# A change to a kernel

A Trainium2 kernel in raw Bass. Each change is traced through the code before it is run; then its result is given, and at the end why.

## The inputs

From the reference program:

~~~python
kernel_name = 'mk_xattn_ffn_d2_seqx_r8_df4a0a'
~~~

The reference program's inputs, by name, type and shape:

~~~text
x: float32 [64, 64, 128]
ctx_768: float32 [64, 64, 96]
mask_BxS_bf1: bool [64, 64]
mask_BxS2_bf1: bool [64, 64]
L0_xattn_Wq: float32 [128, 128]
L0_xattn_Wk: float32 [96, 128]
L0_xattn_Wv: float32 [96, 128]
L0_xattn_W_film_in: float32 [128, 256]
L0_xattn_b_film_in: float32 [256]
L0_xattn_W_film_out: float32 [128, 256]
L0_xattn_b_film_out: float32 [256]
L0_xattn_g_norm_in: float32 [128]
L0_xattn_b_norm_in: float32 [128]
L0_xattn_g_norm_out: float32 [128]
L0_xattn_b_norm_out: float32 [128]
L0_xattn_g_ffn: float32 [128]
L0_xattn_b_ffn: float32 [128]
L0_xattn_W1: float32 [128, 512]
L0_xattn_b1: float32 [512]
L0_xattn_W2: float32 [512, 128]
L0_xattn_b2: float32 [128]
L0_xattn_log_dt: float32 [128]
L0_xattn_A_re: float32 [128, 64]
L0_xattn_A_im: float32 [128, 64]
L0_xattn_C_re: float32 [128, 64]
L0_xattn_C_im: float32 [128, 64]
L0_xattn_D_skip: float32 [128]
L0_xattn_mod_gate: float32 []
L0_ffn_rw1: float32 [128, 512]
L0_ffn_rb1: float32 [512]
L0_ffn_rw2: float32 [512, 8]
L0_ffn_rb2: float32 [8]
L0_ffn_ew1: float32 [8, 128, 512]
L0_ffn_eb1: float32 [8, 512]
L0_ffn_ew2: float32 [8, 512, 128]
L0_ffn_eb2: float32 [8, 128]
L1_xattn_Wq: float32 [128, 128]
L1_xattn_bq: float32 [128]
L1_xattn_Wk: float32 [96, 128]
L1_xattn_bk: float32 [128]
L1_xattn_Wv: float32 [96, 128]
L1_xattn_bv: float32 [128]
L1_xattn_Wo: float32 [128, 128]
L1_xattn_bo: float32 [128]
L1_xattn_scale: float32 [1]
L1_ffn_Wg: float32 [8, 128]
L1_ffn_W1: float32 [8, 256, 128]
L1_ffn_b1: float32 [8, 256]
L1_ffn_A1: float32 [8, 16, 128]
L1_ffn_B1: float32 [8, 256, 16]
L1_ffn_W2: float32 [8, 128, 256]
L1_ffn_b2: float32 [8, 128]
L1_ffn_A2: float32 [8, 16, 256]
L1_ffn_B2: float32 [8, 128, 16]
L1_ffn_W3: float32 [8, 256, 128]
L1_ffn_b3: float32 [8, 256]
L1_ffn_A3: float32 [8, 16, 128]
L1_ffn_B3: float32 [8, 256, 16]
~~~

## The kernel

This version passes the check below. Parts that the changes do not touch are left out, as marked.

~~~python
from contextlib import ExitStack
import numpy as np
import concourse.bass as bass
from concourse import mybir
F32 = mybir.dt.float32
U8 = mybir.dt.uint8
I32 = mybir.dt.int32
U32 = mybir.dt.uint32
F32R = mybir.dt.float32r
ALU = mybir.AluOpType
ACT = mybir.ActivationFunctionType
AX = mybir.AxisListType
P = 128
B, T, D = 64, 64, 128
DC = 96
NT = B * T // P
TB = 4
NBLK = NT // TB
H0, DH0 = 4, 32
H1, DH1 = 16, 8
KTOP = 32
NS = 64
HID = 512
NE = 8
# ... lines 25 to 29 left out
TAKEN = -3e38
# ... lines 31 to 40 left out
class Steps:
    def __init__(self, eng, sem):
        self.eng, self.sem, self.n = eng, sem, 0
    def did(self, ins):
        ins.then_inc(self.sem, 1)
        self.n += 1
    def wait(self):
        self.eng.wait_ge(self.sem, self.n)
    def then(self, ins):
        self.did(ins)
        self.wait()
    def passed(self):
        self.eng.sem_inc(self.sem, 1)
        self.n += 1
        self.wait()
    def clear(self):
# ... lines 57 to 62 stand in the diff
        self.own, self.before = [], []
    def sb(self, name, shape, dt=F32, ctx=None):
        return (ctx or self.ctx).enter_context(self.nc.sbuf_tensor(name, shape, dt))
    def ps(self, name, shape, ctx, dt=F32):
        return ctx.enter_context(self.nc.psum_tensor(name, shape, dt))
    def sem(self, name):
        self.own.append(self.nc.alloc_semaphore(name=name))
        return self.own[-1]
    def end_phase(self):
        for h in self.own:
# ... lines 73 to 75 left out
        self.own, self.before = [], self.own
class Tile:
    def __init__(self, t, k, j, fixed):
        self.t, self.k, self.j, self.fixed = t, k, j, fixed
    def by(self, d):
        q = self.j + d
        return Tile(self.t + d, self.k + q // 2, q % 2, self.fixed)
    def real(self):
        return not self.fixed or 0 <= self.t < NT
def sweep(eng, slot, first, lo, hi, last):
    for t in range(first, lo):
        slot(Tile(t, t // 2, t % 2, True))
    with eng.Fori(0, (hi - lo) // 2) as i:
# ... lines 89 to 94 stand in the diff
        eng.wait_ge(sem, n)
def wide(ap, shape):
    return ap.to_broadcast(shape)
def block_statistics(dve, step, src, w):
    for k in range(TB):
        step.did(dve.bn_stats(w["st"][:, k, :], src[:, k, :]))
    step.wait()
# ... lines 102 to 104 left out
def inverse_root(pool, step, w, done):
# ... lines 106 to 115 left out
    m.then_inc(done, 1)
def normalise_block(dve, out, src, w):
    for k in range(TB):
        m = dve.tensor_scalar(out[:, k, :], src[:, k, :], w["mv"][:, k, 0:1], w["rstd"][:, k:k + 1], ALU.subtract, ALU.mult)
    return m
def setup(nc, C, A, G):
    with ExitStack() as ctx:
        vrow = C.sb("vrow", [NVEC, D], ctx=ctx)
        mk8 = C.sb("mk8", [P, NT, T], U8, ctx)
        tm8 = C.sb("tm8", [NT, P], U8, ctx)
# ... lines 126 to 132 stand in the diff
        big = C.sb("big", [P, 8, 2, NS], ctx=ctx)
        ctm = C.sb("ctm", [P, 2, 8, NS], ctx=ctx)
        kpad = C.sb("kpad", [P, P], ctx=ctx)
        st = C.sb("st", [P, NT, 6], ctx=ctx)
        w = {n: C.sb("w_" + n, [P, NT] + k, ctx=ctx) for n, k in (("mv", [2]), ("v", []), ("a", []), ("rstd", []))}
        shift = C.sb("shift", [P, NT], ctx=ctx)
# ... lines 139 to 147 stand in the diff
            def _(sp):
                xv = A["x"].rearrange("(n b) t d -> (b t) n d", b=2)
                for k in range(4):
                    sp.dma_start(G.X[:, 8 * k:8 * k + 8, :], xv[:, 8 * k:8 * k + 8, :]).then_inc(x_loaded[k], 16)
# ... lines 152 to 160 stand in the diff
                    sp.dma_start(mk8[T * b2:T * b2 + T, :, :], src).then_inc(s["masks"], 16)
# ... lines 162 to 168 stand in the diff
                sp.wait_ge(s["kpad"], 1)
                sp.dma_start(G.kd, kpad[:]).then_inc(s["kd"], 16)
                sp.wait_ge(s["kd"], 16)
            @block.gpsimd
            def _(pool):
                pool.memset(G.ident[:], 0.0).then_inc(s["zero"], 1)
                pool.memset(G.triu[:], 1.0).then_inc(s["zero"], 1)
                pool.memset(G.ones[:], 1.0).then_inc(s["zero"], 1)
                pool.memset(G.onesrow[:], 1.0).then_inc(s["zero"], 1)
                pool.wait_ge(s["zero"], 4)
                pool.affine_select(out=G.ident[:], in_=G.ident[:], compare_op=ALU.not_equal, fill=1.0,
                                   base=0, pattern=[[-1, P]], channel_multiplier=1).then_inc(s["ident"], 1)
                pool.affine_select(out=G.triu[:], in_=G.triu[:], compare_op=ALU.is_gt, fill=0.0,
                                   base=0, pattern=[[1, P]], channel_multiplier=-1).then_inc(s["ident"], 1)
                for e in range(NE):
                    pool.memset(G.iota8[:, e:e + 1], float(e - NE)).then_inc(s["ident"], 1)
                pool.memset(kpad[:, 0:T], 0.0).then_inc(s["ident"], 1)
                step = Steps(pool, s["step"])
                pool.wait_ge(s["var"], 1)
                inverse_root(pool, step, w, s["root"])
                pool.wait_ge(s["root"], 1)
                step.then(pool.tensor_tensor(shift[:], w["mv"][:, :, 0], w["rstd"][:], ALU.mult))
                pool.tensor_scalar(shift[:], shift[:], -1.0, None, ALU.mult).then_inc(s["shift"], 1)
                var2 = w2["mv"][:, :, 1]
                step.then(pool.tensor_tensor(var2, w["rstd"][:], w["rstd"][:], ALU.mult))
                step.then(pool.tensor_tensor(var2, var2, w["mv"][:, :, 1], ALU.mult))
                inverse_root(pool, step, w2, s["root"])
                pool.wait_ge(s["masks"], 48)
# ... lines 197 to 209 stand in the diff
                pe.wait_ge(s["vec"], 16 * len(VEC))
# ... lines 211 to 216 stand in the diff
                act.dma_start(kin[:, 1, :], A["L0_xattn_A_im"]).then_inc(s["kin"], 16)
                act.dma_start(kin[:, 2, :], A["L0_xattn_C_re"]).then_inc(s["kin"], 16)
                act.dma_start(kin[:, 3, :], A["L0_xattn_C_im"]).then_inc(s["kin"], 16)
                for name, (at, n) in VEC.items():
                    src = A[name]
                    if len(src.shape) == 1:
                        src = src.rearrange("(c p) -> c p", p=D)
                    else:
                        src = src.rearrange("e (c p) -> (e c) p", p=D)
                    act.dma_start(vrow[at:at + n, :], src).then_inc(s["vec"], 16)
                act.preload_act_table(ACT.Exp)
                act.wait_ge(s["vec_ps"], 1)
                act.activation(G.vec[:], psv[:, 0:NVEC], ACT.Copy).then_inc(s["vec_sb"], 1)
                act.wait_ge(s["vec_sb"], 1)
                at = VEC["L0_xattn_log_dt"][0]
                act.activation(G.dt[:], G.vec[:, at:at + 1], ACT.Exp).then_inc(s["exp"], 1)
                act.wait_ge(s["args"], 1)
                act.activation(kt[:, 3, :], kt[:, 0, :], ACT.Exp).then_inc(s["exp"], 1)
                act.wait_ge(s["args"], 2)
                act.activation(kt[:, 4:6, :], kt[:, 4:6, :], ACT.Sin).then_inc(s["trig"], 1)
                act.wait_ge(s["shift"], 1)
                for t in range(NT):
                    act.activation(G.XT[:, t, :], G.X[:, t, :], ACT.Identity, scale=w["rstd"][:, t:t + 1],
# ... lines 240 to 245 stand in the diff
                for k in range(4):
                    dve.wait_ge(x_loaded[k], 16)
                    for t in range(8 * k, 8 * k + 8):
                        step.did(dve.bn_stats(st[:, t, :], G.X[:, t, :]))
                step.wait()
                for t in range(NT):
                    m = dve.bn_aggr(w["mv"][:, t, :], st[:, t, :])
                m.then_inc(s["var"], 1)
                TT, TS = dve.tensor_tensor, dve.tensor_scalar
                dve.wait_ge(s["kin"], 64)
                dve.wait_ge(s["exp"], 1)
                TS(kt[:, 0, :], kin[:, 0, :], G.dt[:, 0:1], None, ALU.mult).then_inc(s["args"], 1)
# ... lines 258 to 268 left out
                TS(kt[:, 4:6, :], kt[:, 4:6, :], float(np.float32(3.1415925)), float(np.float32(-3.1415925)),
                   ALU.min, ALU.max).then_inc(s["args"], 1)
                dve.wait_ge(s["exp"], 2)
                dve.wait_ge(s["trig"], 1)
# ... lines 273 to 316 left out
                dve.wait_ge(s["ident"], 11)
                for a in range(8):
                    u = wide(zU[:, a:a + 1, :, :], [P, 8, 2, NS])
                    step.then(TT(big[:], zV[:], u, ALU.mult))
                    step.then(dve.tensor_reduce(kpad[:, T + 8 * a:T + 8 * a + 8],
                                                big[:].rearrange("p b c n -> p b (c n)"), AX.X, ALU.add))
                at = VEC["L0_xattn_D_skip"][0]
                TT(kpad[:, T:T + 1], kpad[:, T:T + 1], G.vec[:, at:at + 1], ALU.add).then_inc(s["kpad"], 1)
                dve.wait_ge(s["kpad"], 1)
def first_attention(nc, C, A, G):
    scale = 1.0 / float(np.sqrt(DH0).astype(np.float32))
# ... lines 328 to 354 stand in the diff
                    return ctx_v[bass.ds(t * P, P), :]
                def slot(x):
                    a, c = x.by(3), x.by(-1)
                    if a.real():
                        after(sp, s["turned"], a.t - 1)
                        sp.dma_start(cs[a.j][:], rows(a.t)).then_inc(loaded[a.j], 16)
# ... lines 361 to 375 stand in the diff
                        after(pool, s["attn_turned"], m.t - 1)
                        step.did(pool.tensor_tensor(pr[m.j][:, 0:2, :], pr[m.j][:, 0:2, :], pr[m.j][:, 2:4, :], ALU.add))
                        step.wait()
                        pool.tensor_tensor(at[m.j][:, 0:T], pr[m.j][:, 0, :], pr[m.j][:, 1, :], ALU.add).then_inc(s["attn"], 1)
                    if x.real():
# ... lines 381 to 424 stand in the diff
                        pe.wait_ge(again[j], (vec.k + 1) * 16)
                        pe.matmul(psb[j][0:DC, P:2 * P], cb[j][:], abd[j][:], start=True, stop=True).then_inc(s["u"], 1)
                    if qk.real():
                        j = qk.j
                        pe.wait_ge(s["turned_sb"], qk.t + 1)
                        pe.matmul(psa[j][:, 256:384], G.wq[:], xf[j][:], start=True, stop=True)
                        pe.matmul(psa[j][:, 384:512], G.wk[:], cf[j][:], start=True, stop=True).then_inc(s["qk"], 1)
                    if score.real():
                        j = score.j
                        pe.wait_ge(s["qk_sb"], score.t + 1)
                        after(pe, s["scores_sb"], score.t - 1)
                        for b2 in range(2):
# ... lines 437 to 450 stand in the diff
                copy = lambda out, in_: act.activation(out, in_, ACT.Copy)
                def slot(x):
                    turn, qk, attn, vec, film = (x.by(d) for d in (3, 2, -1, -2, -3))
                    if turn.real():
                        j = turn.j
                        act.wait_ge(s["turned"], turn.t + 1)
                        after(act, s["ctx_kept"], turn.t - 1)
                        copy(xf[j][:], psa[j][:, 0:P])
# ... lines 459 to 465 stand in the diff
                    if qk.real():
                        j = qk.j
                        act.wait_ge(s["qk"], qk.t + 1)
                        after(act, s["scores"], qk.t - 1)
                        copy(qt[j][:], psa[j][:, 256:384])
                        for h in range(H0):
                            rows = slice(DH0 * h, DH0 * h + DH0)
                            m = copy(kb[j][rows, :, h, :], psa[j][rows, 384:512].rearrange("p (b g) -> p b g", b=2))
                        m.then_inc(s["qk_sb"], 1)
                    if film.real():
                        act.wait_ge(s["film"], film.t + 1)
# ... lines 477 to 528 stand in the diff
    with ExitStack() as ctx:
        toe = [C.sb(f"toe{j}", [P, CH, P], ctx=ctx) for j in range(2)]
        psy = [C.ps(f"psy{j}", [P, CH, NT], ctx) for j in range(2)]
        ym = [C.sb(f"ym{j}", [P, NT, CH], ctx=ctx) for j in range(2)]
        yn = [C.sb(f"yn{j}", [P, NT, CH], ctx=ctx) for j in range(2)]
        flip = C.sb("flip", [P, P], ctx=ctx)
        psr = [C.ps(f"psr{j}", [P, TB, D], ctx) for j in range(2)]
        s = {n: C.sem("conv_" + n) for n in ("zero", "flip", "y", "y_film", "y_sum", "step", "rev", "rev_sb")}
        loaded = [C.sem(f"conv_toeplitz_loaded{j}") for j in range(2)]
        with nc.Block() as block:
            @block.sync
            def _(sp):
                sp.wait_ge(s["zero"], 2)
                for g in range(NG):
# ... lines 543 to 545 left out
                    for b2 in range(2):
                        src = bass.AP(G.kd.tensor, g * (CH * P) + 1, [[1, T], [P, CH], [1, T]])
                        sp.dma_start(toe[j][T * b2:T * b2 + T, :, T * b2:T * b2 + T], src).then_inc(loaded[j], 16)
            @block.gpsimd
            def _(pool):
# ... lines 551 to 558 left out
                for j in range(2):
                    pool.memset(toe[j][:], 0.0).then_inc(s["zero"], 1)
                with pool.Fori(0, NG // 2) as i:
                    for j in range(2):
# ... lines 563 to 565 left out
                        pool.tensor_tensor(yn[j][:], ym[j][:], G.FO[:, :, bass.ds(g * CH + D, CH)], ALU.add).then_inc(s["step"], 1)
                        pool.wait_ge(s["step"], g + 1)
                        pool.tensor_tensor(G.XT[:, :, ch], G.XT[:, :, ch], yn[j][:], ALU.add).then_inc(s["y_sum"], 1)
                pool.wait_ge(s["y_sum"], NG + 2)
            @block.tensor
            def _(pe):
                pe.wait_ge(s["flip"], 3)
                with pe.Fori(0, NBLK // 2) as i:
                    for j in range(2):
                        b = i * 2 + j
                        pe.wait_ge(s["rev_sb"], b + 1)
                        pe.matmul(psr[j][:], flip[:], G.XM[:, bass.ds(b * TB, TB), :], start=True, stop=True).then_inc(s["rev"], 1)
# ... lines 578 to 588 left out
            def _(act):
                act.sem_inc(s["rev_sb"], 2)
                act.preload_act_table(ACT.Copy)
                with act.Fori(0, NBLK // 2) as i:
                    for j in range(2):
                        b = i * 2 + j
                        act.wait_ge(s["rev"], b + 1)
                        act.activation(G.XM[:, bass.ds(b * TB, TB), :], psr[j][:], ACT.Copy).then_inc(s["rev_sb"], 1)
            @block.vector
            def _(dve):
                dve.sem_inc(s["y_film"], 2)
                with dve.Fori(0, NG // 2) as i:
                    for j in range(2):
# ... lines 602 to 604 left out
                        dve.tensor_tensor(ym[j][:], psy[j][:].rearrange("p c b -> p b c"),
                                          G.FO[:, :, bass.ds(g * CH, CH)], ALU.mult).then_inc(s["y_film"], 1)
def fold_weights(C, A, G, ctx):
    NC = HE // P
    def two(name, shape):
        return [C.sb(f"fold_{name}{j}", shape, ctx=ctx) for j in range(2)]
# ... lines 611 to 617 left out
    psb = C.ps("fold_psb", [P, 512], ctx)
    psb2 = C.ps("fold_psb2", [P, 512], ctx)
    s = {n: C.sem("fold_" + n) for n in ("bt", "bt_sb", "w", "w_sb")}
    loaded = [C.sem(f"fold_loaded{j}") for j in range(2)]
# ... lines 622 to 662 left out
def turn_rows(nc, C, A, G, tag, gather=False):
    with ExitStack() as ctx:
        def two(name, shape):
            return [C.sb(f"{tag}{name}{j}", shape, ctx=ctx) for j in range(2)]
        xs = two("xs", [P, TB, D])
# ... lines 668 to 770 left out
def first_mlp_and_router(nc, C, A, G, clear, load):
    gv, bv = VEC["L0_xattn_g_ffn"][0], VEC["L0_xattn_b_ffn"][0]
    b1, rb1 = VEC["L0_xattn_b1"][0], VEC["L0_ffn_rb1"][0]
    NH = HID // P
    with ExitStack() as ctx:
        def two(name, shape):
            return [C.sb(f"{name}{j}", shape, ctx=ctx) for j in range(2)]
# ... lines 778 to 780 left out
        xs, xf, xf1 = two("mlp_xs", [P, TB, D]), two("mlp_xf", [D, TB * P]), two("rt_xf", [D, TB * P])
        hs, rs = two("mlp_hs", [P, NH, TB * P]), two("rt_rs", [P, NH, TB * P])
# ... lines 783 to 800 left out
        var, root = ([C.sem(f"mlp_{n}{q}") for q in range(3)] for n in ("var", "root"))
# ... lines 802 to 804 left out
        with nc.Block() as block:
# ... lines 806 to 908 left out
            def _(dve):
                step = Steps(dve, s["dve"])
                dve.wait_ge(s["weights"], 8 * 16)
                for t in range(-2, NBLK + 2):
                    close, last = t - 1, t - 2
# ... lines 914 to 948 left out
                src, k = 0, 1
                while k < NT:
                    dve.tensor_copy(run[1 - src][:, 0:k, :], run[src][:, 0:k, :])
                    step.then(dve.tensor_tensor(run[1 - src][:, k:NT, :], run[src][:, k:NT, :], run[src][:, 0:NT - k, :], ALU.add))
                    src, k = 1 - src, 2 * k
# ... lines 954 to 964 left out
                slot, keep = w["m"][:, 0, :], w["m"][:, 1, :]
# ... lines 966 to 978 left out
def prepare_biases(C, A, tag, name, ctx):
    gs = C.sb(tag + "gs", [P, NBLK, TB, 32], ctx=ctx)
    bd = C.sb(tag + "bd", [P, TB, D], ctx=ctx)
    zero, loaded = C.sem(tag + "zero"), C.sem(tag + "loaded")
    def clear(pool):
        pool.memset(bd[:], 0.0).then_inc(zero, 1)
        pool.memset(gs[:], 0.0).then_inc(zero, 1)
# ... lines 986 to 991 left out
def add_gated_biases(nc, C, G, tag, memory, beside=None):
# ... lines 993 to 1036 left out
def first_experts(nc, C, A, G):
    eb1 = VEC["L0_ffn_eb1"][0]
    S = CAP // P
    with ExitStack() as ctx:
# ... lines 1041 to 1057 left out
        with nc.Block() as block:
# ... lines 1059 to 1076 left out
            def _(pe):
                def turn(e):
# ... lines 1079 to 1117 left out
                    dve.tensor_copy(xt[e % 2][:], pst[:]).then_inc(s["turned_sb"], 1)
# ... lines 1119 to 1121 left out
def second_attention(nc, C, A, G):
    bqi, bki, bvi = (VEC["L1_xattn_" + n][0] for n in ("bq", "bk", "bv"))
    HG = 4
    W = 2 * (DH1 + 1)
    with ExitStack() as ctx:
        def two(name, shape):
            return [C.sb(f"a1_{name}{j}", shape, ctx=ctx) for j in range(2)]
        wq, wk, wv, wo = (C.sb("a1_w" + n, [k, D], ctx=ctx) for n, k in (("q", D), ("k", DC), ("v", DC), ("o", D)))
# ... lines 1130 to 1136 left out
        mx, dd, pp = two("mx", [P, H1]), two("dd", [P, H1, T]), two("pp", [P, H1, T])
# ... lines 1138 to 1140 left out
        pss = [C.ps(f"a1_pss{h}", [P, 2, 512], ctx) for h in range(2)]
# ... lines 1142 to 1146 left out
        with nc.Block() as block:
            SWEEP = (-2, 3, 29, NT + 1)
# ... lines 1149 to 1155 left out
            def _(pool):
# ... lines 1157 to 1171 left out
                pool.sem_inc(s["zero"], 1)
                def slot(x):
                    g = x.by(1)
                    if g.real():
                        after(pool, s["v"], g.t - 1)
                        pool.tensor_copy(c2[g.j][:], G.ctxT[:, bass.ds(g.t * P, P)]).then_inc(s["c2"], 1)
                sweep(pool, slot, *SWEEP)
            @block.tensor
            def _(pe):
                pe.wait_ge(s["weights"], 96)
                def scores(g, half):
# ... lines 1183 to 1194 left out
                def slot(x):
# ... lines 1196 to 1232 left out
            def _(act):
# ... lines 1234 to 1236 left out
                ident = ACT.Identity
                def exp(x, half):
# ... lines 1239 to 1242 left out
                def slot(x):
                    a, g, c = x.by(2), x.by(1), x.by(-1)
                    exp(x, 1)
                    if c.real():
                        act.wait_ge(s["o_turned"], c.t + 1)
                        act.activation(of[c.j][:], pso[:, 384:512], ident, bias=G.vec[:, bvi:bvi + 1]).then_inc(s["of"], 1)
                    if g.real():
                        act.wait_ge(s["v"], g.t + 1)
                    if a.real():
                        act.wait_ge(s["qk"], a.t + 1)
                        act.activation(qt[a.j][:], psx[:, 0:P], ident, scale=sca[:, 0:1], bias=bqs[:, 0:1])
                        k = psx[:, P:2 * P].rearrange("p (b k) -> p b k", b=2)
                        for h in range(HG):
                            m = act.activation(kb[a.j][:, :, h, :], k, ident, scale=m4[:, h:h + 1], bias=bk4[:, h:h + 1])
                        m.then_inc(s["qk_sb"], 1)
                    if g.real():
                        v = psx[:, 2 * P:3 * P].rearrange("p (k c d) -> p k c d", c=2, d=DH1)
                        for b in range(2):
                            for odd in range(2):
                                m = act.activation(vb[g.j][T * odd:T * odd + T, b, :, odd, 0:DH1],
                                                   v[T * b:T * b + T, :, odd, :], ACT.Copy)
                        m.then_inc(s["v_sb"], 1)
                    if x.real():
                        for half in range(2):
                            act.wait_ge(s["turned"], x.t * 2 + half + 1)
                            act.activation(pt[x.j][:, 4 * half:4 * half + 4, :], psp[half][:], ACT.Copy).then_inc(s["turned_sb"], 1)
                    exp(g, 0)
                sweep(act, slot, *SWEEP)
            @block.vector
            def _(dve):
# ... lines 1273 to 1277 left out
                dve.sem_inc(s["ready"], 1)
                step.then(dve.tensor_tensor(G.X[:], G.X[:], wide(bo[:].unsqueeze(1), [P, NT, D]), ALU.add))
                step.clear()
                def centre(g, half):
# ... lines 1282 to 1285 left out
                    src = pss[half][:, :, 0:HG * T].rearrange("p g (h k) -> p g h k", h=HG)
# ... lines 1287 to 1290 left out
                    dve.tensor_tensor(out, src, wide(m.unsqueeze(3), [P, 2, HG, T]), ALU.subtract).then_inc(s["scores_sb"], 1)
                def slot(x):
                    g, c = x.by(1), x.by(-1)
                    if c.real():
                        dve.wait_ge(s["o"], c.t + 1)
                        o = pso[:, 0:2 * W * (H1 // 2)].rearrange("p (k b c d) -> p b k c d", b=2, c=2, d=DH1 + 1)
                        r = rc[c.j][:].rearrange("p (k c) -> p k c", c=2)
                        y = oo[c.j][:].rearrange("p (k c) d -> p k c d", c=2)
                        for b in range(2):
                            rows = slice(T * b, T * b + T)
                            step.did(dve.reciprocal(r[rows], o[rows, b, :, :, DH1]))
                        step.wait()
                        for b in range(2):
                            rows = slice(T * b, T * b + T)
                            m = dve.tensor_tensor(y[rows], o[rows, b, :, :, 0:DH1], wide(r[rows].unsqueeze(3), [T, H1 // 2, 2, DH1]), ALU.mult)
                        m.then_inc(s["o_sb"], 1)
                    centre(g, 0)
                    if c.real():
                        dve.wait_ge(s["y"], c.t + 1)
                        row = G.X[:, c.t, :]
                        dve.tensor_tensor(row, row, pso[:, 384:512], ALU.add).then_inc(s["x"], 1)
                    centre(g, 1)
                    if g.real() or c.real():
                        step.clear()
                sweep(dve, slot, *SWEEP)
def second_router(nc, C, A, G, clear, load):
    with ExitStack() as ctx:
# ... lines 1318 to 1321 left out
        psw = C.ps("g1_psw", [P, NE], ctx)
# ... lines 1323 to 1356 left out
def second_experts(nc, C, A, G):
    b1i, b3i = VEC["L1_ffn_b1"][0], VEC["L1_ffn_b3"][0]
    NC = HE // P
    with ExitStack() as ctx:
        def two(name, shape, dt=F32):
            return [C.sb(f"e1_{name}{j}", shape, dt, ctx=ctx) for j in range(2)]
# ... lines 1363 to 1372 left out
        with nc.Block() as block:
# ... lines 1374 to 1393 left out
            def _(pe):
# ... lines 1395 to 1402 left out
                def slot(e, b, n, j):
                    if isinstance(b, int) and b == 0:
                        pe.wait_ge(s["w_low"], e + 1)
                    if e == 0:
                        pe.wait_ge(s["x_low"], b + 1)
                    x, xl = (m[:, bass.ds(b * TB * P, TB * P)] for m in (XH, XL))
                    for c in range(NC):
                        for m in range(2):
                            after(pe, hh_sb[c], n)
                            pe.matmul(psh[m][c][:], wh[e % 2][:, m, c, :], x, start=True, stop=False)
                            pe.matmul(psh[m][c][:], wh[e % 2][:, m, c, :], xl, start=False, stop=False)
                            pe.matmul(psh[m][c][:], wl[e % 2][:, m, c, :], x, start=False, stop=True).then_inc(h_ps[m][c], 1)
                    if isinstance(b, int) and b == 0:
                        if e > 0:
                            product(e - 1, n - 1, 1 - j)
                    else:
                        product(e, n - 1, 1 - j)
# ... lines 1420 to 1422 left out
            def _(act):
                act.preload_act_table(ACT.Silu)
                def slot(e, b, n, j):
                    for c in range(NC):
                        k = b1i + NC * e + c
                        act.wait_ge(h_ps[0][c], n + 1)
                        act.activation(sg[j][:, c, :], psh[0][c][:], ACT.Silu, bias=G.vec[:, k:k + 1]).then_inc(silu[c], 1)
# ... lines 1430 to 1440 left out
            def _(dve):
                def cut(e):
                    dve.tensor_copy(wh[e % 2][:], G.w13[:, e, :, :, :]).then_inc(s["w_high"], 1)
                def take(e, b, n, j):
# ... lines 1445 to 1447 left out
                    for k in range(TB):
                        row = G.X[:, bass.ds(b * TB + k, 1), :].rearrange("p a d -> p (a d)")
# ... lines 1450 to 1452 left out
                def slot(e, b, n, j):
                    for c in range(NC):
                        k = b3i + NC * e + c
                        dve.wait_ge(h_ps[1][c], n + 1)
                        dve.wait_ge(silu[c], n + 1)
                        dve.scalar_tensor_tensor(hh[j][:, c, :], psh[1][c][:], G.vec[:, k:k + 1], sg[j][:, c, :],
                                                 ALU.add, ALU.mult).then_inc(hh_sb[c], 1)
                    if isinstance(b, int) and b == 0:
                        if e > 0:
                            take(e - 1, NBLK - 1, n - 1, 1 - j)
                    else:
                        take(e, b - 1, n - 1, 1 - j)
# ... lines 1465 to 1471 left out
def program(nc, A, out, last=99):
    with ExitStack() as ctx:
        C, G = Chip(nc, ctx), Globals()
        G.kd = nc.dram_tensor("s4d_kernel", (D, P), F32, kind="Internal").ap()
        G.slots_in = nc.dram_tensor("slots_in", (NE * CAP + 2 * B * T, D), F32, kind="Internal").ap()
        G.slots_out = nc.dram_tensor("slots_out", (NE * CAP, D), F32, kind="Internal").ap()
        G.out = out
        G.X = C.sb("X", [P, NT, D])
        G.XT = C.sb("XT", [P, NT, D])
        G.ctxT = C.sb("ctxT", [DC, B * T])
        G.ident = C.sb("ident", [P, P])
        G.triu = C.sb("triu", [P, P])
        G.ones = C.sb("ones", [P, P])
        G.onesrow = C.sb("onesrow", [1, P])
        G.iota8 = C.sb("iota8", [P, NE])
        G.vec = C.sb("vec", [P, NVEC])
        G.tmask = C.sb("tmask", [P, NT])
        G.mg = C.sb("mg", [P, 1])
        G.dt = C.sb("dt", [P, 1])
        G.rstd2 = C.sb("rstd2", [P, NT])
        with ExitStack() as early:
            G.XM = C.sb("XM", [P, NT, D], ctx=early)
            G.FO = C.sb("FO", [P, NT, 256], ctx=early)
            G.pen = C.sb("pen", [P, NT, T], ctx=early)
            G.gin = C.sb("gin", [P, D], ctx=early)
            G.bin = C.sb("bin", [P, D], ctx=early)
# ... lines 1498 to 1505 stand in the diff
                first_attention(nc, C, A, G)
                C.end_phase()
            if last >= 2:
                convolution(nc, C, A, G)
                C.end_phase()
        with ExitStack() as late:
# ... lines 1512 to 1518 left out
            if last >= 3:
                with ExitStack() as ctx2:
                    memory, clear, load = prepare_biases(C, A, "gb0_", "L0_ffn_eb2", ctx2)
# ... lines 1522 to 1533 left out
            if last >= 8:
                turn_rows(nc, C, A, G, "turn3_")
                C.end_phase()
                with ExitStack() as ctx2:
                    memory, clear, load = prepare_biases(C, A, "gb1_", "L1_ffn_b2", ctx2)
# ... lines 1539 to 1546 left out
def kernel(**inputs):
# ... lines 1548 to 1550 left out
    arrays, args = {}, {}
    for name, a in inputs.items():
        a = np.ascontiguousarray(a)
        arrays[f"in_{name}"] = a
        args[name] = nc.dram_tensor(f"in_{name}", a.shape, mybir.dt.from_np(a.dtype), kind="ExternalInput").ap()
# ... lines 1556 to 1559 left out
~~~

## The check

Each version is built for the chip and then run in the instruction-level simulator with its race detector on. The run must end, and the outputs must be finite and agree with the reference within bounds. A version can fail by a data race, a semaphore race, a deadlock, NaN or inf, wrong values, a read of memory that it has not written, or a refusal by the build. The simulator fills memory that was never written with NaN and refuses most reads of bytes that still belong to an earlier tile.

## Change 1, to the kernel above

~~~diff
--- before.py
+++ after.py
@@ -57,6 +57,15 @@
         self.wait()
         self.eng.sem_clear(self.sem)
         self.n = 0
+class Marks:
+    def __init__(self, eng, sem):
+        self.eng, self.sem, self.n = eng, sem, 0
+    def did(self, ins):
+        ins.then_inc(self.sem, 1)
+        self.n += 1
+        return self.n
+    def wait(self, n):
+        self.eng.wait_ge(self.sem, n)
 class Chip:
     def __init__(self, nc, ctx):
         self.nc, self.ctx = nc, ctx
@@ -89,6 +98,9 @@
         for q in range(2):
             slot(Tile(i * 2 + (lo + q), i + (lo + q) // 2, (lo + q) % 2, False))
     for t in range(hi, last):
+        slot(Tile(t, t // 2, t % 2, True))
+def march(slot, first, last):
+    for t in range(first, last):
         slot(Tile(t, t // 2, t % 2, True))
 def after(eng, sem, n):
     if not isinstance(n, int) or n > 0:
@@ -126,7 +138,8 @@
         tmf = C.sb("tmf", [NT, P], ctx=ctx)
         kin = C.sb("kin", [P, 4, NS], ctx=ctx)
         film0 = C.sb("film0", [P, 512], ctx=ctx)
-        frow0 = C.sb("frow0", [1, 512], ctx=ctx)
+        fmg = C.sb("fmg", [P, 512], ctx=ctx)
+        wvt = C.sb("wvt", [D, DC], ctx=ctx)
         kt = C.sb("kt", [P, 16, NS], ctx=ctx)
         zV = C.sb("zV", [P, 8, 2, NS], ctx=ctx)
         zU = C.sb("zU", [P, 8, 2, NS], ctx=ctx)
@@ -139,9 +152,11 @@
         w2 = {"mv": C.sb("w_mv2", [P, NT, 2], ctx=ctx), "v": C.sb("w_v2", [P, NT], ctx=ctx), "a": w["a"], "rstd": G.rstd2}
         psv = C.ps("psv", [P, 512], ctx)
         pst = C.ps("pst", [P, 512], ctx)
+        psw = C.ps("psw", [P, 512], ctx)
         s = {n: C.sem("setup_" + n) for n in (
             "kin", "vec", "masks", "film", "rest", "zero", "ident", "vec_ps", "vec_sb",
-            "exp", "args", "trig", "var", "root", "shift", "kpad", "kd", "dve", "act", "pool", "step", "tmf", "tm_ps")}
+            "exp", "args", "trig", "var", "root", "shift", "kpad", "kd", "dve", "act", "pool", "step", "tmf", "tm_ps",
+            "wv", "wvt_ps", "wvt", "film_mg", "fold_ps", "fold")}
         x_loaded = [C.sem(f"setup_x{k}") for k in range(4)]
         with nc.Block() as block:
             @block.sync
@@ -152,9 +167,10 @@
                 for k, name in enumerate(("L0_xattn_W_film_in", "L0_xattn_W_film_out")):
                     sp.dma_start(film0[:, 256 * k:256 * k + 256], A[name]).then_inc(s["film"], 16)
                 for k, name in enumerate(("L0_xattn_b_film_in", "L0_xattn_b_film_out")):
-                    sp.dma_start(frow0[:, 256 * k:256 * k + 256],
+                    sp.dma_start(G.filmw[DC:DC + 1, 256 * k:256 * k + 256],
                                  A[name].rearrange("(a n) -> a n", a=1)).then_inc(s["film"], 16)
                 sp.dma_start(G.mg[:], A["L0_xattn_mod_gate"].partition_broadcast(P)).then_inc(s["film"], 16)
+                sp.dma_start(G.wv[:], A["L0_xattn_Wv"]).then_inc(s["wv"], 16)
                 m = A["mask_BxS2_bf1"]
                 for b2 in range(2):
                     src = bass.AP(m.tensor, b2 * T, [[0, T], [2 * T, NT], [1, T]])
@@ -162,7 +178,7 @@
                 sp.dma_start(tm8[:], A["mask_BxS_bf1"].rearrange("(n b) t -> n (b t)", b=2)).then_inc(s["masks"], 16)
                 loads = [(G.gin[:], A["L0_xattn_g_norm_in"].partition_broadcast(P)),
                          (G.bin[:], A["L0_xattn_b_norm_in"].partition_broadcast(P)),
-                         (G.wq[:], A["L0_xattn_Wq"]), (G.wk[:], A["L0_xattn_Wk"]), (G.wv[:], A["L0_xattn_Wv"])]
+                         (G.wq[:], A["L0_xattn_Wq"]), (G.wk[:], A["L0_xattn_Wk"])]
                 for dst, src in loads:
                     sp.dma_start(dst, src).then_inc(s["rest"], 16)
                 sp.wait_ge(s["rest"], 16 * len(loads))
@@ -197,13 +213,15 @@
                 pool.tensor_scalar(G.pen[:], mk8[:], -MASKED, MASKED, ALU.mult, ALU.add).then_inc(s["pool"], 1)
                 pool.tensor_copy(tmf[:], tm8[:]).then_inc(s["tmf"], 1)
                 pool.wait_ge(s["film"], 80)
-                pool.tensor_scalar(G.film[:], film0[:], G.mg[:, 0:1], None, ALU.mult).then_inc(s["pool"], 1)
-                pool.tensor_scalar(G.frow[:], frow0[:], G.mg[0:1, 0:1], None, ALU.mult).then_inc(s["pool"], 1)
-                pool.wait_ge(s["pool"], 3)
+                pool.tensor_scalar(fmg[:], film0[:], G.mg[:, 0:1], None, ALU.mult).then_inc(s["film_mg"], 1)
+                row = G.filmw[DC:DC + 1, :]
+                pool.wait_ge(s["film_mg"], 1)
+                pool.tensor_scalar(row, row, G.mg[DC:DC + 1, 0:1], None, ALU.mult).then_inc(s["pool"], 1)
+                pool.wait_ge(s["pool"], 2)
                 for k in range(2):
-                    pool.tensor_scalar(G.frow[:, 256 * k:256 * k + D], G.frow[:, 256 * k:256 * k + D],
-                                       1.0, None, ALU.add).then_inc(s["pool"], 1)
-                pool.wait_ge(s["pool"], 5)
+                    one = G.filmw[DC:DC + 1, 256 * k:256 * k + D]
+                    pool.tensor_scalar(one, one, 1.0, None, ALU.add).then_inc(s["pool"], 1)
+                pool.wait_ge(s["pool"], 4)
             @block.tensor
             def _(pe):
                 pe.wait_ge(s["ident"], 1)
@@ -211,6 +229,11 @@
                 pe.transpose(psv[:, 0:NVEC], vrow[:], G.ident[0:NVEC, 0:NVEC]).then_inc(s["vec_ps"], 1)
                 pe.wait_ge(s["tmf"], 1)
                 pe.transpose(pst[:, 0:NT], tmf[:], G.ident[0:NT, 0:NT]).then_inc(s["tm_ps"], 1)
+                pe.wait_ge(s["wv"], 16)
+                pe.transpose(psw[:, 0:DC], G.wv[:], G.ident[0:DC, 0:DC]).then_inc(s["wvt_ps"], 1)
+                pe.wait_ge(s["wvt"], 1)
+                pe.wait_ge(s["film_mg"], 1)
+                pe.matmul(psw[0:DC, :], wvt[:], fmg[:], start=True, stop=True).then_inc(s["fold_ps"], 1)
             @block.scalar
             def _(act):
                 act.dma_start(kin[:, 0, :], A["L0_xattn_A_re"]).then_inc(s["kin"], 16)
@@ -240,6 +263,10 @@
                                    bias=shift[:, t:t + 1])
                 act.wait_ge(s["tm_ps"], 1)
                 act.activation(G.tmask[:], pst[:, 0:NT], ACT.Copy, scale=1.0 / H0).then_inc(s["vec_sb"], 1)
+                act.wait_ge(s["wvt_ps"], 1)
+                act.activation(wvt[:], psw[:, 0:DC], ACT.Copy).then_inc(s["wvt"], 1)
+                act.wait_ge(s["fold_ps"], 1)
+                act.activation(G.filmw[0:DC, :], psw[0:DC, :], ACT.Copy).then_inc(s["fold"], 1)
             @block.vector
             def _(dve):
                 step = Steps(dve, s["dve"])
@@ -328,27 +355,26 @@
     with ExitStack() as ctx:
         def two(name, shape):
             return [C.sb(f"{name}{j}", shape, ctx=ctx) for j in range(2)]
-        xs, cs, cb = two("xs", [P, D]), two("cs", [P, DC]), two("cb", [P, DC])
+        cs, cb = two("cs", [P, DC]), two("cb", [P, DC])
         xf, cf = two("xf", [D, P]), two("cf", [DC, P])
         qt, kb = two("qt", [P, P]), two("kb", [P, 2, H0, T])
         sc, wk_, m8 = two("sc", [P, H0, T]), two("work", [P, H0, T]), two("m8", [P, H0, 4, 8])
         dd, ee, pr = two("dd", [P, H0, T]), two("ee", [P, H0, T]), two("pr", [P, H0, T])
         rs, at, abd = two("rs", [P, 2, H0]), two("at", [P, P]), two("abd", [P, P])
-        us, ct, fi = two("us", [DC, P]), two("ct", [D, P]), two("fi", [P, 256])
+        us, fi = two("us", [DC + 1, P]), two("fi", [P, 256])
         xn = C.sb("xn", [P, D], ctx=ctx)
         psa = [C.ps(f"psa{j}", [P, 512], ctx) for j in range(2)]
         pss = [C.ps(f"pss{j}", [P, 512], ctx) for j in range(2)]
         psb = [C.ps(f"psb{j}", [P, 512], ctx) for j in range(2)]
         psf = [C.ps(f"psf{j}", [P, 512], ctx) for j in range(2)]
         s = {n: C.sem("att0_" + n) for n in (
-            "xs", "turned", "turned_sb", "qk", "qk_sb", "scores", "scores_sb", "max", "diff", "exp",
-            "attn", "attn_turned", "attn_sb", "u", "u_sb", "c", "c_sb", "film", "film_sb", "mod",
+            "turned", "turned_sb", "qk", "qk_sb", "scores", "scores_sb", "max", "diff", "exp",
+            "attn", "attn_turned", "attn_sb", "u", "u_sb", "film", "film_sb", "mod",
             "ctx_kept", "zero", "weights", "dve", "pool")}
         loaded = [C.sem(f"att0_ctx_loaded{j}") for j in range(2)]
         again = [C.sem(f"att0_ctx_again{j}") for j in range(2)]
         ctx_v = A["ctx_768"].rearrange("b t d -> (b t) d")
         with nc.Block() as block:
-            SWEEP = (-3, 5, 27)
             @block.sync
             def _(sp):
                 def rows(t):
@@ -361,15 +387,16 @@
                     if c.real():
                         after(sp, s["u"], c.t - 1)
                         sp.dma_start(cb[c.j][:], rows(c.t)).then_inc(again[c.j], 16)
-                sweep(sp, slot, *SWEEP, NT + 1)
+                march(slot, -3, NT + 1)
             @block.gpsimd
             def _(pool):
                 step = Steps(pool, s["pool"])
                 for j in range(2):
                     for m in (kb[j], abd[j], at[j]):
                         pool.memset(m[:], 0.0).then_inc(s["zero"], 1)
+                    pool.memset(us[j][:], 1.0).then_inc(s["zero"], 1)
                 def slot(x):
-                    j, a, g, c, m = x.j, x.by(3), x.by(4), x.by(-4), x.by(-1)
+                    j, a, c, m = x.j, x.by(3), x.by(-4), x.by(-1)
                     if m.real():
                         pool.wait_ge(s["weights"], m.t + 1)
                         step.then(pool.tensor_tensor(pr[m.j][:], pr[m.j][:], wide(rs[m.j][:, 1, :].unsqueeze(2), [P, H0, T]), ALU.mult))
@@ -381,44 +408,35 @@
                         pool.wait_ge(s["max"], x.t + 1)
                         pool.tensor_tensor(dd[j][:], sc[j][:], wide(m8[j][:, :, 0, 0:1], [P, H0, T]),
                                            ALU.subtract).then_inc(s["diff"], 1)
-                    if g.real():
-                        after(pool, s["turned"], g.t - 1)
-                        pool.tensor_copy(xs[g.j][:], G.XT[:, g.t, :]).then_inc(s["xs"], 1)
                     if a.real():
                         pool.wait_ge(s["turned_sb"], a.t + 1)
                         pool.tensor_copy(G.ctxT[:, bass.ds(a.t * P, P)], cf[a.j][:]).then_inc(s["ctx_kept"], 1)
                     if c.real():
-                        step.then(pool.tensor_tensor(xn[:], G.XT[:, c.t, :], wide(G.rstd2[:, bass.ds(c.t, 1)], [P, D]), ALU.mult))
+                        step.then(pool.tensor_tensor(xn[:], G.XT[:, c.t, :], wide(G.rstd2[:, c.t:c.t + 1], [P, D]), ALU.mult))
                         step.then(pool.tensor_tensor(xn[:], xn[:], G.gin[:], ALU.mult))
                         step.then(pool.tensor_tensor(xn[:], xn[:], G.bin[:], ALU.add))
                         pool.wait_ge(s["film_sb"], c.t + 1)
                         step.then(pool.tensor_tensor(xn[:], xn[:], fi[c.j][:, 0:D], ALU.mult))
                         pool.tensor_tensor(G.XM[:, c.t, :], xn[:], fi[c.j][:, D:2 * D], ALU.add).then_inc(s["mod"], 1)
-                    if m.real() or c.real():
-                        step.clear()
                     if c.real():
                         pool.wait_ge(s["mod"], c.t + 1)
-                for j in range(1):
-                    pool.tensor_copy(xs[j][:], G.XT[:, j, :]).then_inc(s["xs"], 1)
-                sweep(pool, slot, *SWEEP, NT + 4)
+                march(slot, -3, NT + 4)
             @block.tensor
             def _(pe):
-                pe.wait_ge(s["zero"], 6)
+                pe.wait_ge(s["zero"], 8)
                 def slot(x):
                     turn, qk, score, attn, vec, film = (x.by(d) for d in (3, 2, 1, -1, -2, -3))
                     if turn.real():
                         j = turn.j
-                        pe.wait_ge(s["xs"], turn.t + 1)
                         after(pe, s["qk_sb"], turn.t - 1)
-                        pe.transpose(psa[j][:, 0:P], xs[j][:], G.ident[:])
+                        pe.transpose(psa[j][:, 0:P], G.XT[:, turn.t, :], G.ident[:])
                         pe.wait_ge(loaded[j], (turn.k + 1) * 16)
                         pe.transpose(psa[j][0:DC, P:2 * P], cs[j][:], G.ident[:]).then_inc(s["turned"], 1)
                     if film.real():
                         j = film.j
-                        pe.wait_ge(s["c_sb"], film.t + 1)
+                        pe.wait_ge(s["u_sb"], film.t + 1)
                         after(pe, s["film_sb"], film.t - 1)
-                        pe.matmul(psf[j][:], ct[j][:], G.film[:], start=True, stop=False)
-                        pe.matmul(psf[j][:], G.onesrow[:], G.frow[:], start=False, stop=True).then_inc(s["film"], 1)
+                        pe.matmul(psf[j][:], us[j][:], G.filmw[:], start=True, stop=True).then_inc(s["film"], 1)
                     if vec.real():
                         j = vec.j
                         pe.wait_ge(s["attn_sb"], vec.t + 1)
@@ -437,14 +455,11 @@
                             mm = pe.matmul(pss[j][T * b2:T * b2 + T, 0:H0 * T], qt[j][:, T * b2:T * b2 + T],
                                            kb[j][:, b2, :, :], start=True, stop=True)
                         mm.then_inc(s["scores"], 1)
-                    if vec.real():
-                        pe.wait_ge(s["u_sb"], vec.t + 1)
-                        pe.matmul(psb[vec.j][:, 256:384], G.wv[:], us[vec.j][:], start=True, stop=True).then_inc(s["c"], 1)
                     if attn.real():
                         pe.wait_ge(s["attn"], attn.t + 1)
-                        after(pe, s["c_sb"], attn.t - 1)
+                        after(pe, s["u_sb"], attn.t - 1)
                         pe.transpose(psb[attn.j][:, 0:P], at[attn.j][:], G.ident[:]).then_inc(s["attn_turned"], 1)
-                sweep(pe, slot, *SWEEP, NT + 3)
+                march(slot, -3, NT + 3)
             @block.scalar
             def _(act):
                 act.preload_act_table(ACT.Exp)
@@ -459,7 +474,7 @@
                         copy(cf[j][:], psa[j][0:DC, P:2 * P]).then_inc(s["turned_sb"], 1)
                     if vec.real():
                         act.wait_ge(s["u"], vec.t + 1)
-                        copy(us[vec.j][:], psb[vec.j][0:DC, P:2 * P]).then_inc(s["u_sb"], 1)
+                        copy(us[vec.j][0:DC, :], psb[vec.j][0:DC, P:2 * P]).then_inc(s["u_sb"], 1)
                     if x.real():
                         act.wait_ge(s["diff"], x.t + 1)
                         act.activation(ee[x.j][:], dd[x.j][:], ACT.Exp, scale=scale).then_inc(s["exp"], 1)
@@ -477,52 +492,69 @@
                         after(act, s["mod"], film.t - 1)
                         copy(fi[film.j][:], psf[film.j][:, 0:256])
                         copy(G.FO[:, film.t, :], psf[film.j][:, 256:512]).then_inc(s["film_sb"], 1)
-                    if vec.real():
-                        act.wait_ge(s["c"], vec.t + 1)
-                        copy(ct[vec.j][:], psb[vec.j][:, 256:384]).then_inc(s["c_sb"], 1)
                     if attn.real():
                         j = attn.j
                         act.wait_ge(s["attn_turned"], attn.t + 1)
                         copy(abd[j][0:T, 0:T], psb[j][0:T, 0:T])
                         copy(abd[j][T:P, T:P], psb[j][0:T, T:P]).then_inc(s["attn_sb"], 1)
-                sweep(act, slot, *SWEEP, NT + 3)
+                march(slot, -3, NT + 3)
             @block.vector
             def _(dve):
-                dve.wait_ge(s["zero"], 6)
-                step = Steps(dve, s["dve"])
-                def select(x):
-                    t, j = x.t, x.j
-                    dve.wait_ge(s["scores"], t + 1)
-                    dve.tensor_tensor(sc[j][:], pss[j][:, 0:H0 * T].rearrange("p (h g) -> p h g", h=H0),
-                                      wide(G.pen[:, bass.ds(t, 1), :], [P, H0, T]), ALU.add).then_inc(s["scores_sb"], 1)
-                    dve.wait_ge(s["scores_sb"], t + 1)
-                    step.passed()
-                    src = sc[j]
-                    for r in range(KTOP // 8):
-                        for h in range(H0):
-                            mx = dve.max(m8[j][:, h, r, :], src[:, h, :])
-                            if r == 0 and h == H0 - 1:
-                                mx.then_inc(s["max"], 1)
-                            else:
-                                step.did(mx)
-                        if r == 0:
-                            dve.wait_ge(s["max"], t + 1)
-                            step.passed()
+                dve.wait_ge(s["zero"], 8)
+                own = Marks(dve, s["dve"])
+                flat = lambda m: m[:].rearrange("p h g -> p (h g)")
+                last = {}
+                def top(x, r, src, ready):
+                    marks = []
+                    for h in range(H0):
+                        if r > 0:
+                            own.wait(ready[h])
+                        mx = dve.max(m8[x.j][:, h, r, :], src[:, h, :])
+                        if r == 0 and h == H0 - 1:
+                            mx.then_inc(s["max"], 1)
                         else:
-                            step.wait()
-                        for h in range(H0):
-                            step.did(dve.match_replace(wk_[j][:, h, :], m8[j][:, h, r, :], src[:, h, :], TAKEN))
-                        step.wait()
-                        src = wk_[j]
-                    dve.wait_ge(s["exp"], t + 1)
-                    flat = lambda m: m[j][:].rearrange("p h g -> p (h g)")
-                    after(dve, s["attn"], t - 1)
-                    step.then(dve.scalar_tensor_tensor(flat(pr), flat(wk_), TAKEN / 3, flat(ee), ALU.is_le, ALU.mult))
-                    step.then(dve.tensor_reduce(rs[j][:, 0, :], pr[j][:], AX.X, ALU.add))
-                    step.then(dve.reciprocal(rs[j][:, 1, :], rs[j][:, 0, :]))
-                    dve.tensor_scalar(rs[j][:, 1, :], rs[j][:, 1, :], G.tmask[:, bass.ds(t, 1)], None, ALU.mult).then_inc(s["weights"], 1)
-                    step.clear()
-                sweep(dve, select, 0, 2, NT, NT)
+                            marks.append(own.did(mx))
+                    return marks
+                def replace(x, r, src, h, found):
+                    if r == 0 and h == H0 - 1:
+                        dve.wait_ge(s["max"], x.t + 1)
+                    else:
+                        own.wait(found[h])
+                    return own.did(dve.match_replace(wk_[x.j][:, h, :], m8[x.j][:, h, r, :], src[:, h, :], TAKEN))
+                def slot(x):
+                    t, j, p = x.t, x.j, x.by(-1)
+                    if p.real():
+                        dve.wait_ge(s["exp"], p.t + 1)
+                        after(dve, s["attn"], p.t - 1)
+                        own.wait(last[p.t])
+                        masked = own.did(dve.scalar_tensor_tensor(flat(pr[p.j]), flat(wk_[p.j]), TAKEN / 3, flat(ee[p.j]),
+                                                                  ALU.is_le, ALU.mult))
+                    if x.real():
+                        dve.wait_ge(s["scores"], t + 1)
+                        dve.tensor_tensor(sc[j][:], pss[j][:, 0:H0 * T].rearrange("p (h g) -> p h g", h=H0),
+                                          wide(G.pen[:, t:t + 1, :], [P, H0, T]), ALU.add).then_inc(s["scores_sb"], 1)
+                    if p.real():
+                        own.wait(masked)
+                        summed = own.did(dve.tensor_reduce(rs[p.j][:, 0, :], pr[p.j][:], AX.X, ALU.add))
+                    if x.real():
+                        dve.wait_ge(s["scores_sb"], t + 1)
+                        found = top(x, 0, sc[j], None)
+                    if p.real():
+                        own.wait(summed)
+                        inverse = own.did(dve.reciprocal(rs[p.j][:, 1, :], rs[p.j][:, 0, :]))
+                    if x.real():
+                        done = [replace(x, 0, sc[j], h, found) for h in range(2)]
+                    if p.real():
+                        own.wait(inverse)
+                        dve.tensor_scalar(rs[p.j][:, 1, :], rs[p.j][:, 1, :], G.tmask[:, p.t:p.t + 1], None,
+                                          ALU.mult).then_inc(s["weights"], 1)
+                    if x.real():
+                        done += [replace(x, 0, sc[j], h, found) for h in range(2, H0)]
+                        for r in range(1, KTOP // 8):
+                            found = top(x, r, wk_[j], done)
+                            done = [replace(x, r, wk_[j], h, found) for h in range(H0)]
+                        last[t] = done[-1]
+                march(slot, 0, NT + 1)
 def convolution(nc, C, A, G):
     CH = 16
     NG = D // CH
@@ -1498,8 +1530,7 @@
             G.wq = C.sb("wq", [P, P], ctx=early)
             G.wk = C.sb("wk", [DC, P], ctx=early)
             G.wv = C.sb("wv", [DC, D], ctx=early)
-            G.film = C.sb("film", [P, 512], ctx=early)
-            G.frow = C.sb("frow", [1, 512], ctx=early)
+            G.filmw = C.sb("filmw", [DC + 1, 512], ctx=early)
             setup(nc, C, A, G)
             C.end_phase()
             if last >= 1:
~~~

### Trace

1. Hunks in order.
 - `class Marks`: counter over one semaphore; `did` returns the mark.
 - `march`: static unroll with `Tile(..., True)`.
 - Setup buffers: `frow0` out; `fmg` [128,512], `wvt` [128,96] and PSUM `psw` in; six semaphores added.
 - Setup SP: film biases go to `G.filmw[96:97]`; `G.wv` gets semaphore `wv`; `loads` has 4 entries.
 - Setup Pool: `fmg`, the row scaled in place, `pool` counts 2 and 4.
 - Setup PE/ACT: transpose `G.wv`, copy to `wvt`, matmul, copy to `G.filmw[0:96]`.
 - Attention: `xs`, `ct` and the `c` matmul out; `us` [97,128] with a ones row; all sweeps become `march`; Vector work is rewritten so tile t-1's tail mixes with tile t's head.
 - Globals: `film`, `frow` out; `filmw` [97,512] in.

2. Shapes and algebra of the fold. `pe.transpose(psw[:, 0:DC], G.wv[:], G.ident[0:DC, 0:DC])` takes [96,128] to [128,96]. `matmul(psw[0:DC, :], wvt, fmg)` has K=128, M=96, N=512 fp32, exactly one bank, and gives Wv @ (mg*film). The old result was (Wv.T us).T @ film, or us.T @ Wv @ film. The new film matmul has K=97 on both `us` and `filmw`. Row 96 contributes 1 * (mg*bias, plus 1 on columns 0:128 and 256:384), the old `frow`. Only rounding differs.

3. Are the fold's operands ready, and is `psw` free? `wv` reaches 16 with its DMA; the identity is covered by the first `ident` wait. ACT copies `psw` after `wvt_ps`, PE overwrites it only after `wvt` >= 1, and `film_mg` >= 1 covers `fmg`. ACT's last copy waits on `fold_ps`. No engine pair meets in that bank.

4. Does the row see its data? There are 2+2+1 film DMAs, so `wait_ge(s["film"], 80)` is the full count. `pool` counts: `pen` 1, row 2, two `one` adds 3 and 4. The waits 2 and 4 agree, and the adds follow the scaling. ACT writes partitions 0 to 95 and Pool partition 96, so the bytes are disjoint. Start partition 96 on both row and `G.mg` is aligned. No Pool operand is in PSUM.

5. Can setup deadlock? PE's `film_mg` wait hangs on Pool, which waits on `var`, `root`, `masks`, `film`, none of which comes from PE's tail. ACT's two new waits are last in its stream. SP never waits on them. No cycle among the printed lines. Nobody waits on `fold`, but the next reader is in another Block, as with `G.tmask`, whose `vec_sb` increment has no printed later wait; the Block end is what orders both.

6. Space. Per partition the globals lose 2048 (film and frow 4096 out, filmw 2048 in); setup gains 2048+384-2048. Attention loses xs and ct. Growth is negative. PSUM in setup is three banks as printed.

7. PE reads `G.XT[:, turn.t, :]` directly. No printed attention line writes `XT`; Pool only reads it. `psa[j]` for tile 2 waits `qk_sb` >= 1, which follows ACT's turn copies and qk copies of tile 0 in ACT order. The `xs` waits and increments left together.

8. Initial values: Pool's zero increments are (3+1)*2=8, and both waits say 8. `us` is memset to 1 over 97 partitions; ACT's `us[0:DC]` copy waits on `u`, issued by PE after `zero` 8, so row 96 stays 1.

9. Is `us[j]` overwritten while film still reads it? ACT writes us(t) in slot t+2. Film(t-2) is issued in PE slot t+1, and ACT's slot t+1 film branch waits `film` >= t-1. For t=2: ACT slot 3 waits film >= 1, then slot 4 copies. The order is explicit.

10. `psb`, now without `c_sb`. Tile 2: the attn transpose waits `after(pe, s["u_sb"], 1)`, so ACT's read of u(0) is complete. The u(2) matmul then waits `attn_sb` >= 3, so the `abd` copies have left the bank. ACT reads u(2) after `u`; PE next touches the bank at tile 4 after `u_sb` >= 3. `abd` rewrite for tile 2 (ACT slot 3) follows the slot 2 wait on u(0). No collision.

11. Vector by hand. Slot 0: scores(0); `scores_sb` waited; top r=0 gives marks 1,2,3 and `max`=1; replaces h0..3 wait 1, 2, 3 and `max` and become 4..7. Then r=1: max marks 8..11 wait 4..7, replaces 12..15. r=2 ends at 23, r=3 at 31; `last[0]`=31. Slot 1: exp >= 1, mark 31 waited, masked=32; sc(1); wait 32, summed=33; maxes 34..36; wait 33, inverse=37; replaces 38 and 39; wait 37, then `weights`=1; replaces 40 and 41. `done` has four entries indexed by head, `found` three at r=0 with head 3 using `max`. A middle tile adds 34 marks, ending near 1088 in all. Slot 32: x is not real, only p=31 runs, and its names are all set in that slot. These stay small.

12. Are same-engine hazards covered, given that the Vector engine's automatic per-op DRAIN is not a data fence? Masked reads `wk_` after `last`; reduce after masked; reciprocal after summed; the tmask scale after inverse. In-place `match_replace` at r>0 waits its own head's max. No dependent pair lacks a mark.

13. Double buffers under the delayed tail, tile t against t-2. `ee`: ACT exp(t) waits diff(t), behind max(t), issued after slot t-1 waited masked(t-2). `wk_`: same mark. `sc`, `m8` and `dd`: Vector slot t-1 waits exp(t-2), which follows Pool's subtraction. `pr` and `rs`: `after(dve, s["attn"], p.t - 1)` at p=2 demands attn >= 1, after Pool's last reads of tile 0. Heads 0 to 2 of `m8` reach Pool by Vector's FIFO order before head 3's `max`.

14. Deadlock in slots: Pool slot s waits weights(s-1), from Vector slot s. That needs exp(s-1), from ACT slot s-1 and Pool's diff(s-1) in slot s-1, plus scores(s), from PE slot s-1 ahead of its attn branch. PE slot s-1 needs `attn_sb`(s-3) and `qk_sb`(s), both ACT slot s-2. Each edge points to an earlier slot or an earlier place. Pool's c branch needs film_sb(s-4), ACT slot s-1. Last trips: Vector ends at 32, PE and ACT at slot 34 (film 31), Pool at 35 (c 31).

15. Removed `step.clear()` on Pool: `Steps` keeps n, and each wait uses the running total with one incrementing engine. `xn` reuse is still held by `wait_ge(s["mod"], c.t + 1)`. The `dve` marks likewise have a single source.

16. Weighing: every trail closes. The riskiest new access is the `us[j]` reuse across the film matmul, closed by ACT's `act.wait_ge(s["film"], film.t + 1)` one slot earlier; next is the `ee`/`wk_` read delayed by a slot, closed by `own.wait(masked)`. Residual doubt lies in left-out lines and rounding of the folded product ahead of the router. The forecast is a pass.

Verdict before the run: it passes the check (chance of passing: 88 in 100).

### Result

The version passed the check. It also gave the right result on a Trainium2 chip.

## Why change 1 passed

A near version failed with a data race:

~~~text
RaceCondition: Serialization hazard (Pool instruction with Q7 core 6 writing SBUF partitions 96-111 then Pool instruction with Q7 core 0 writing SBUF partitions 96-111): the earlier instruction is Pool instruction #61 and engine Pool is only synchronized with Pool instructions through #58 when the current instruction issues; two Q7 cores both reading, or both writing, the same 16 SBUF partitions at the same time can corrupt data and hang the Pool engine (seen on trn2 hardware). Make the Pool engine wait for the earlier instruction's completion before it issues the current one.
Earlier instruction:
[cut]
~~~

From that version to this one:

~~~diff
--- before.py
+++ after.py
@@ -395,5 +395,5 @@
                     for m in (kb[j], abd[j], at[j]):
                         pool.memset(m[:], 0.0).then_inc(s["zero"], 1)
-                    pool.memset(us[j][DC:DC + 1, :], 1.0).then_inc(s["zero"], 1)
+                    pool.memset(us[j][:], 1.0).then_inc(s["zero"], 1)
                 def slot(x):
                     j, a, c, m = x.j, x.by(3), x.by(-4), x.by(-1)
~~~

The easiest place to break is the ones row that the folded film matmul needs in partition 96 of `us[j]`. The passing line `pool.memset(us[j][:], 1.0)` starts at partition 0, so Q7 core 6 writes partition 96, the core that also served partitions 96-111 in the preceding memsets of `kb[j]`, `abd[j]` and `at[j]`. The same core writes that group each time and the memsets write different tensors, so no wait is needed between them here.

The near version wrote `us[j][DC:DC + 1, :]`. Cores are counted from the operand's start partition, so core 0 wrote partition 96 while core 6 could still be in a full-height memset. The message reports this pair of cores and the missing Pool wait; instruction #61 is likely the `at[j]` memset of the first trip. The rule comes from the message; the GPSIMD page adds that consecutive Pool instructions are no barrier between cores.

Setup also has Pool operands that start at partition 96, in `row = G.filmw[DC:DC + 1, :]`. There `pool.wait_ge(s["film_mg"], 1)` stands before the first one and `pool.wait_ge(s["pool"], 4)` after the last. The rest of `us[j]` is overwritten by ACT only after `u`, behind PE's `zero` wait of 8.

The trace in hindsight. The pass rests on the recounted waits of steps 8 to 14: `zero` at 8, marks 31 after the first slot and 1088 at the end, last slots 32, 34 and 35. The real risk was not tested. Step 8 noted that `us` is set "over 97 partitions" and step 4 that partition 96 "is aligned", but neither asked which Q7 core serves partition 96. The result settles the doubt about the folded product's rounding for this check's inputs, and shows that the left-out lines hide no failure there.

To carry over. When a Pool instruction is added that touches only upper partitions, count its cores from its own start partition and look for a Pool completion wait between it and neighbouring Pool instructions on the same 16 partitions.
